# A change to a kernel

A Trainium2 kernel in raw Bass. Each change is traced through the code before it is run; then its result is given, and at the end why.

## The inputs

From the reference program:

~~~python
kernel_name = 'mk_decoder_preln_d1_seqx_r8_c2bf46'
~~~

The reference program's inputs, by name, type and shape:

~~~text
x: float32 [64, 64, 256]
ctx_2048: float32 [64, 64, 256]
L0_attn_wqkv: float32 [768, 256]
L0_attn_wg: float32 [256, 256]
L0_attn_wo: float32 [256, 256]
L0_attn_gn_weight: float32 [4]
L0_attn_gn_bias: float32 [4]
L0_xattn_Wq: float32 [256, 256]
L0_xattn_bq: float32 [256]
L0_xattn_Wk: float32 [256, 256]
L0_xattn_bk: float32 [256]
L0_xattn_Wv: float32 [256, 256]
L0_xattn_bv: float32 [256]
L0_xattn_Wo: float32 [256, 256]
L0_xattn_bo: float32 [256]
L0_ffn_w_gate: float32 [16, 256]
L0_ffn_wg: float32 [16, 256, 176]
L0_ffn_wu: float32 [16, 256, 176]
L0_ffn_wd: float32 [16, 176, 256]
L0_ffn_sg: float32 [256, 352]
L0_ffn_su: float32 [256, 352]
L0_ffn_sd: float32 [352, 256]
~~~

## The kernel

This version passes the check below. Parts that the changes do not touch are left out, as marked.

~~~python
from collections import namedtuple
from contextlib import ExitStack
import numpy as np
import concourse.bass as bass
from concourse import mybir
F32 = mybir.dt.float32
BF16 = mybir.dt.bfloat16
I32 = mybir.dt.int32
U32 = mybir.dt.uint32
ALU = mybir.AluOpType
ACT = mybir.ActivationFunctionType
AX_X = mybir.AxisListType.X
P = 128
BATCH, SEQ, D = 64, 64, 256
TOKENS = BATCH * SEQ
NT = TOKENS // P
KC = D // P
RH, RD = 4, 64
ROT = RD // 2
XH, XD = 16, 16
E, TOPK, INNER = 16, 4, 176
HI = INNER // 2
SH = 2 * INNER
SHC = [(0, 128), (128, 128), (256, 96)]
# ... lines 25 to 38 left out
def tile_at(n, c):
    return Tile(2 * n + c, n + c // 2, c % 2)
def constants():
# ... lines 42 to 46 left out
    scale = base[None, :] ** ((t - SEQ // 2) / f(512.0))[:, None]
    scale = np.concatenate([scale, scale], axis=-1)
# ... lines 49 to 57 left out
    decay = np.stack([np.where(own, g ** np.maximum(lag, 0).astype(f), f(0)) for g in gamma], axis=1)
# ... lines 59 to 75 left out
def build(nc, io, out, rows_dram):
    with ExitStack() as ctx:
        def sb(name, shape, dt=F32):
            return ctx.enter_context(nc.sbuf_tensor(name, shape, dt))
# ... lines 80 to 84 left out
        w_o = sb("w_o", [P, KC, D])
# ... lines 86 to 89 left out
        w_sg = sb("w_sg", [P, KC, SH])
        w_su = sb("w_su", [P, KC, SH])
        w_sd = sb("w_sd", [P, len(SHC), D])
# ... lines 93 to 96 left out
        ident = sb("ident", [P, P])
        head_mean = sb("head_mean", [P, P])
        before_f = sb("before_f", [P, P])
        before = sb("before", [P, P], BF16)
        ones = sb("ones", [P, P], BF16)
        small = sb("small", [P, 64])
        expert_no, region0, minus_half, eye3 = small[:, 0:16], small[:, 16:32], small[:, 32:36], small[0:3, 36:39]
# ... lines 104 to 113 left out
        xin = pair("xin", [P, D])
        ctx_t = pair("ctx_t", [P, KC, P])
        x1 = pair("x1", [P, D])
        x2 = pair("x2", [P, D])
        xn1 = sb("xn1", [P, D])
        xn2 = sb("xn2", [P, D])
        row3 = pair("row3", [P, RW])
        xn3 = [r[:, 0:D] for r in row3]
        token_no = sb("token_no", [P, NT])
        stats = [sb(f"stats{s}", [P, 6]) for s in range(3)]
# ... lines 124 to 129 stand in the diff
        cos_part = sb("cos_part", [P, 2, P])
        sin_part = sb("sin_part", [P, 2, P])
        qk_rot = sb("qk_rot", [P, 2, P])
        k_pass = sb("k_pass", [P, P])
        q_rot = sb("q_rot", [P, RH, P])
# ... lines 135 to 141 stand in the diff
        gvar = sb("gvar", [P, 4])
        grstd = sb("grstd", [P, 4])
        gscale = sb("gscale", [P, 4])
        gshift = sb("gshift", [P, 4])
# ... lines 146 to 153 left out
        my = sb("my", [P, KC, P])
# ... lines 155 to 164 left out
        attn_n = sb("attn_n", [P, D])
        attn_t = sb("attn_t", [P, KC, P])
# ... lines 167 to 180 left out
        sh_a = sb("sh_a", [P, len(SHC), P])
        x3 = pair("x3", [P, D])
# ... lines 183 to 193 left out
        def carve(t, widths):
            flat, lists, at = t[:, :, :].rearrange("p a b -> p (a b)"), [], 0
            for number, cols in widths:
                lists.append([flat[:, at + q * cols:at + (q + 1) * cols] for q in range(number)])
                at += number * cols
# ... lines 199 to 205 left out
        tile_tmp = sb("tile_tmp", [P, NET])
        two = sb("two", [P, 1])
        bank = [ctx.enter_context(nc.psum_tensor(f"bank{b}", [P, 512], F32)) for b in range(8)]
# ... lines 209 to 220 stand in the diff
        xin_in = [sem(f"xin_in{p}") for p in range(2)]
        ctx_in = [sem(f"ctx_in{p}") for p in range(2)]
        scat_done = [sem(f"scat_done{p}") for p in range(2)]
        xe_in = [sem(f"xe_in{b}") for b in range(XB)]
        x3_done = [sem(f"x3_done{p}") for p in range(2)]
# ... lines 226 to 233 left out
        def stage_tiles(n, c):
            peeled = type(n) is int
            return [tile_at(n, c - s) if not peeled or 0 <= c - s < NT else None for s in range(STAGES)]
        def through(n, c, s):
            t = tile_at(n, c - s).t + 1
            return min(max(t, 0), NT) if type(n) is int else t
        def at(T, op, *more):
            if T:
                op(T, *more)
        def past(eng, s, v):
            if type(v) is int and v <= 0:
                return
            eng.wait_ge(s, v)
        def alone(eng, s, v):
            if type(v) is int and v <= 0:
                return
            eng.wait_ge(s, v)
            eng.sem_inc(S["passed"], 1)
# ... lines 252 to 259 left out
        def _(sp):
            def load_x(T):
                past(sp, S["x1_out"], T.t - 1)
                sp.dma_start(xin[T.p][:, :], io["x"][bass.ds(T.t * P, P), :]).then_inc(xin_in[T.p], 16)
            def load_ctx(T):
# ... lines 265 to 278 left out
            for dst, src in ((w_xq, "w_xq"), (w_xkv, "w_xkv"), (w_xo, "w_xo"), (w_route, "w_route"), (w_sg, "w_sg"), (w_su, "w_su")):
                sp.dma_start(flat(dst[:, :, :]), io[src]).then_inc(S["weights_in"], 16)
            for j, (r0, rows) in enumerate(SHC):
                sp.dma_start(w_sd[0:rows, j, :], io["w_sd"][r0:r0 + rows, :]).then_inc(S["weights_in"], 16)
# ... lines 283 to 291 left out
            def store_x3(T):
                sp.wait_ge(S["xall_out"], T.t + 1)
                sp.dma_start(out[bass.ds(T.t * P, P), :], x3[T.p][:, :]).then_inc(x3_done[T.p], 16)
# ... lines 295 to 303 stand in the diff
                if peeled and LOOPS <= c - LOOP0 - 2 * LOOPS + LOOPS < E:
                    load_expert(c - LOOP0 - LOOPS)
            steps(sp, step)
            for p in range(2):
                sp.wait_ge(scat_done[p], 16 * TOPK * NT // 2)
# ... lines 309 to 323 left out
            for p in range(2):
                sp.wait_ge(x3_done[p], 16 * NT // 2)
        @block.gpsimd
        def _(pl):
            nc.gpsimd.memset(q_rot[:, :, :], 0.0)
            nc.gpsimd.memset(q_pass[:, :, :], 0.0)
# ... lines 330 to 338 stand in the diff
                past(pl, S["qrot_out"], T.t)
                nc.gpsimd.tensor_tensor(qk_rot[:, :, :], cos_part[:, :, :], sin_part[:, :, :], ALU.add
                                        ).then_inc(S["rot_out"], 1)
            def values(T, q):
                pl.wait_ge(S["prob_out"], T.t + 1)
                past(pl, S["attn_out"], QCH * T.t + q - 1)
# ... lines 345 to 347 left out
                nc.gpsimd.tensor_tensor(o, pr.unsqueeze(2).to_broadcast([P, QH, XD, XH]),
                                        vv.unsqueeze(1).to_broadcast([P, QH, XD, XH]), ALU.mult).then_inc(S["av_out"], 1)
            def tanh_part(T):
                pl.wait_ge(S["rec_out"], T.t + 1)
                past(pl, S["mish_out"], T.t)
                nc.gpsimd.tensor_tensor(th_g[:, :], n_g[:, :], rec_g[:, :], ALU.mult).then_inc(S["th_out"], 1)
            def group_affine(T):
                pl.wait_ge(S["gvar_out"], T.t + 1)
                past(pl, S["y_out"], T.t)
                nc.gpsimd.tensor_tensor(grstd[:, :], gvar[:, :], minus_half, ALU.pow).then_inc(S["pchain"], 1)
                pl.wait_ge(S["pchain"], 3 * T.t + 1)
                nc.gpsimd.tensor_tensor(gscale[:, :], grstd[:, :], gn_w[:, :], ALU.mult).then_inc(S["pchain"], 1)
                pl.wait_ge(S["pchain"], 3 * T.t + 2)
                nc.gpsimd.tensor_tensor(grstd[:, :], moments[:, 0:4], gscale[:, :], ALU.mult).then_inc(S["pchain"], 1)
                pl.wait_ge(S["pchain"], 3 * T.t + 3)
                nc.gpsimd.tensor_tensor(gshift[:, :], gn_b[:, :], grstd[:, :], ALU.subtract).then_inc(S["gaff_out"], 1)
            def gate(T):
                pl.wait_ge(S["y_out"], T.t + 1)
                pl.wait_ge(S["mish_out"], T.t + 1)
                nc.gpsimd.tensor_tensor(my[:, :, :], mish[:, :].rearrange("p (k t) -> p k t", k=KC), y_sb[:, :, :],
                                        ALU.mult).then_inc(S["my_out"], 1)
            def scatter(T):
                alone(pl, S["rows_out"], T.t + 1)
                for k in range(TOPK):
                    pl.indirect_dma_start(rows_dram, bass.IndirectOffsetOnAxis(ap=row_u[T.p][:, k:k + 1], axis=0),
# ... lines 373 to 390 stand in the diff
                alone(pl, xe_in[b], 16 * (turn + 1))
                nc.gpsimd.tensor_copy(token[b][:, :], xe[b][:, D + E:RW])
                nc.gpsimd.tensor_copy(weight[b][:, :], xe[b][:, bass.ds(e + D, 1)]).then_inc(S["meta_out"], 1)
            def add_rows(j, b):
                alone(pl, S["add_done"], 16 * j)
                alone(pl, S["ey_out"], j + 1)
                pl.indirect_dma_start(out, bass.IndirectOffsetOnAxis(ap=token[b][:, :], axis=0), ye[b % 2], None,
                                      compute_op=ALU.add).then_inc(S["add_done"], 16)
            pl.wait_ge(S["tab_out"], 1)
            pl.wait_ge(S["dump_in"], 16)
            for p in range(2):
                pl.wait_ge(x3_done[p], 16 * NT // 2)
# ... lines 403 to 412 left out
        def _(act):
            def copy_t(T, dst, ready, done):
                act.wait_ge(ready, T.t + 1)
                nc.scalar.activation(dst.rearrange("p a b -> p (a b)"), bank[0][:, 0:D], ACT.Copy).then_inc(done, 1)
            def kv_copy(T):
# ... lines 418 to 420 left out
            def route_exp(T):
                act.wait_ge(S["lmax_out"], T.t + 1)
                nc.scalar.activation(exp_l[:, :], bank[3][:, 0:E], ACT.Exp, bias=neg_max[:, 0:1],
                                     accum_out=sum_l[:, 0:1]).then_inc(S["expl_out"], 1)
            def value_copy(T):
# ... lines 426 to 428 left out
            def pass_copy(T):
# ... lines 430 to 434 left out
            def rot_copy(T):
                act.wait_ge(S["rot_out"], T.t + 1)
                for h in range(RH):
                    r = slice(ROT * h, ROT * h + ROT)
                    last = nc.scalar.activation(q_rot[r, h, :], qk_rot[r, 0, :], ACT.Copy)
                last.then_inc(S["qrot_out"], 1)
            def gate_exp(T):
                act.wait_ge(S["gm_out"], T.t + 1)
                past(act, S["ng_out"], T.t)
                nc.scalar.activation(e_g[:, :], gm[:, :], ACT.Exp).then_inc(S["eg_out"], 1)
            def gate_rec(T):
                act.wait_ge(S["ng_out"], T.t + 1)
                nc.scalar.activation(ln_g[:, :], n_g[:, :], ACT.Ln, bias=two[:, 0:1]).then_inc(S["achain"], 1)
                act.wait_ge(S["achain"], T.t + 1)
                past(act, S["th_out"], T.t)
                nc.scalar.activation(rec_g[:, :], ln_g[:, :], ACT.Exp, scale=-1.0).then_inc(S["rec_out"], 1)
            def shared_silu(T):
                act.wait_ge(S["sg_ps"], T.t + 1)
                past(act, S["sha_out"], T.t)
# ... lines 454 to 463 stand in the diff
                nc.scalar.activation(prob[T.p][:, :], score_sub[:, :], ACT.Exp).then_inc(S["prob_out"], 1)
            def group_norm(T):
                act.wait_ge(S["gaff_out"], T.t + 1)
                past(act, S["my_out"], T.t)
                for j in range(4):
                    last = nc.scalar.activation(
                        y_sb[:, j // 2, SEQ * (j % 2):SEQ * (j % 2) + SEQ], bank[6][:, SEQ * j:SEQ * j + SEQ],
                        ACT.Identity, bias=gshift[:, j:j + 1], scale=gscale[:, j:j + 1])
                last.then_inc(S["y_out"], 1)
            act.wait_ge(S["consts"], 1)
# ... lines 474 to 494 stand in the diff
                past(act, S["egu_ps"], j - 1)
                nc.scalar.activation(xeT[p].rearrange("p a b -> p (a b)"), bank[p][:, 0:D], ACT.Copy).then_inc(S["eT_sb"], 1)
            def silu(j, p):
                act.wait_ge(S["egu_ps"], j + 1)
                past(act, S["ea_out"], j - 1)
                nc.scalar.activation(he[p], bank[2 + p][:, 0:INNER], ACT.Silu).then_inc(S["eh_out"], 1)
            def weigh(j, b):
                act.wait_ge(S["ey_ps"], j + 1)
                act.wait_ge(S["meta_out"], j + 1)
                past(act, S["add_done"], 16 * (j - 1))
                nc.scalar.activation(ye[b % 2], bank[6 + b % 2][:, 0:D], ACT.Copy, scale=weight[b][:, 0:1]
# ... lines 506 to 516 left out
            groups(act, NET // XB - 1, lambda n, j, b: expert_step(n, j, b, first=type(j) is int and j == 0), XB)
            for b in range(XB):
                expert_step(NET // XB - 1, NET - XB + b, b, turn=b < XB - 2, up=b < XB - 1)
            weigh(NET - 1, XB - 1)
        @block.tensor
        def _(pe):
            pe.wait_ge(S["tables_in"], 16 * 10)
            pe.wait_ge(S["ret_weights_in"], 16 * 4)
# ... lines 525 to 532 stand in the diff
                    last = nc.tensor.transpose(bank[0][:, k * P:(k + 1) * P], src[:, k * P:(k + 1) * P], ident[:, :])
# ... lines 534 to 539 stand in the diff
                for k in range(KC):
                    mm(bank[5][:, 0:D], xT2[:, k, :], w_xq[:, k, :], start=(k == 0), stop=False)
                add_bias(bank[5][:, 0:D], 0, D, True).then_inc(S["q_ps"], 1)
            def keys_values(T):
                pe.wait_ge(ctx_in[T.p], 16 * (T.half + 1))
                for k in range(KC):
                    mm(bank[6][:, :], ctx_t[T.p][:, k, :], w_xkv[:, k, :], start=(k == 0), stop=False)
                add_bias(bank[6][:, :], D, 2 * D, True).then_inc(S["kv_ps"], 1)
            def logits(T):
                pe.wait_ge(S["xT3_sb"], T.t + 1)
                for k in range(KC):
                    last = mm(bank[3][:, 0:E], xT3[:, k, :], w_route[:, k, :], start=(k == 0), stop=(k == KC - 1))
                last.then_inc(S["logit_ps"], 1)
            def rot_in(T):
                pe.wait_ge(S["xT1_sb"], T.t + 1)
                for f in range(4):
                    for k in range(KC):
                        last = mm(bank[1][:, f * P:(f + 1) * P], w_qk[:, k, f, :], xT1[:, k, :], start=(k == 0), stop=(k == KC - 1))
                last.then_inc(S["qk_ps"], 1)
            def pass_in(T):
                for f in range(2):
                    for k in range(KC):
                        mm(bank[2][:, f * P:(f + 1) * P], w_qk[:, k, 4 + f, :], xT1[:, k, :], start=(k == 0), stop=(k == KC - 1))
                for k in range(KC):
                    last = mm(bank[2][:, D:2 * D], xT1[:, k, :], w_v[:, k, :], start=(k == 0), stop=(k == KC - 1))
                last.then_inc(S["pv_ps"], 1)
            def gate_in(T):
                past(pe, S["mish_out"], T.t)
                for f in range(KC):
                    for k in range(KC):
                        last = mm(bank[4][:, f * P:(f + 1) * P], w_g[:, k, f * P:(f + 1) * P], xT1[:, k, :],
                                  start=(k == 0), stop=(k == KC - 1))
                last.then_inc(S["g_ps"], 1)
            def cross_out(T):
# ... lines 574 to 580 stand in the diff
                mm(bank[3][:, E:2 * E], ones[:, :], chosen[:, :], start=True, stop=True).then_inc(S["rank_ps"], 1)
            def ret_scores(T):
                pe.wait_ge(S["qrot_out"], T.t + 1)
                pe.wait_ge(S["pass_out"], T.t + 1)
                mm(bank[3][:, :], qk_rot[:, 1, :], q_rot[:, :, :].rearrange("p h t -> p (h t)"), start=True, stop=False)
                mm(bank[3][:, :], k_pass[:, :], q_pass[:, :, :].rearrange("p h t -> p (h t)"), start=False,
                   stop=True).then_inc(S["sc_ps"], 1)
            def shared_in(T, w, b, done):
                pe.wait_ge(S["xT3_sb"], T.t + 1)
                for j, (r0, rows) in enumerate(SHC):
                    for k in range(KC):
                        last = mm(bank[b][0:rows, j * P:(j + 1) * P], w[:, k, r0:r0 + rows], xT3[:, k, :],
                                  start=(k == 0), stop=(k == KC - 1))
                last.then_inc(done, 1)
            def retain(T):
                pe.wait_ge(S["att_out"], T.t + 1)
                pe.wait_ge(S["v_out"], T.t + 1)
                for h in range(RH):
                    last = mm(bank[6][RD * (h % 2):RD * (h % 2) + RD, (h // 2) * P:(h // 2 + 1) * P],
                              v_sb[:, h * RD:(h + 1) * RD], att_t[:, h * P:(h + 1) * P], start=True, stop=True)
                last.then_inc(S["ret_ps"], 1)
            def group_moments(T):
                pe.wait_ge(S["sums_out"], T.t + 1)
                mm(bank[3][:, 0:8], head_mean[:, :], sums[:, :], start=True, stop=True).then_inc(S["stat_ps"], 1)
# ... lines 605 to 674 stand in the diff
            pe.wait_ge(S["tab_out"], 1)
            def e_turn(j, turn, b):
                p = b % 2
                pe.wait_ge(xe_in[b], 16 * (turn + 1))
                past(pe, S["eT_sb"], j - 1)
                for k in range(KC):
                    last = nc.tensor.transpose(bank[p][:, k * P:(k + 1) * P], xe[b][:, k * P:(k + 1) * P], ident[:, :])
                last.then_inc(S["eT_ps"], 1)
            def expert_of(j):
                return pe.value_load(table[0:1, 0, bass.ds(j, 1)], min_val=0, max_val=E - 1)
            def e_up(j, e, p):
                pe.wait_ge(S["eT_sb"], j + 1)
                past(pe, S["ea_out"], j - 1)
                for k in range(KC):
                    last = mm(bank[2 + p][:, 0:2 * INNER], xeT[p][:, k, :],
                              w_gu[:, bass.ds(e, 1), k, :].rearrange("p e n -> p (e n)"), start=(k == 0), stop=(k == KC - 1))
                last.then_inc(S["egu_ps"], 1)
            def e_turn2(j, p):
                pe.wait_ge(S["ea_out"], j + 1)
                past(pe, S["eaT_sb"], j - 1)
                for k in range(2):
                    last = nc.tensor.transpose(bank[4 + p][0:HI, k * P:(k + 1) * P], ae[p][:, k * HI:(k + 1) * HI], ident[:, :])
                last.then_inc(S["eaT_ps"], 1)
            def e_down(j, e, p):
                pe.wait_ge(S["eaT_sb"], j + 1)
                past(pe, S["ey_out"], j - 1)
                for k in range(2):
                    last = mm(bank[6 + p][:, 0:D], aeT[p][:, k, :],
# ... lines 703 to 729 left out
        def _(dve):
# ... lines 731 to 744 left out
            link(v.scalar_tensor_tensor(out=bias_r[:, :], in0=bias_mid[:, :], scalar=eye3[:, 1:2], in1=bias_r[:, :],
                                        op0=ALU.mult, op1=ALU.add))
            link(v.scalar_tensor_tensor(out=bias_parts[:, :], in0=bias_lo[:, :], scalar=eye3[:, 2:3], in1=bias_r[:, :],
                                        op0=ALU.mult, op1=ALU.add))
# ... lines 749 to 753 left out
            v.tensor_copy(padding[:, D + E:RW], small[:, 57:58]).then_inc(S["padding_out"], 1)
            v.memset(chosen[:, :], 0.0).then_inc(S["prep"], 1)
            ch = {k: sem(f"chain_{k}") for k in ("ln1", "ln2", "ln3", "gn", "top", "rows", "soft")}
# ... lines 757 to 784 stand in the diff
                    dve.wait_ge(S["kv_out"], T.t + 1)
                past(dve, S["score_out"], QCH * T.t + q - 1)
                qq = bank[5][:, q * QH * XD:(q + 1) * QH * XD].rearrange("p (h d) -> p h d", d=XD)
                kk = kv[T.p][:, 0:D].rearrange("p (g d) -> p g d", d=XD)
                v.tensor_tensor(prod[:, q % 2, :].rearrange("p (h g d) -> p h g d", h=QH, g=XH),
                                qq.unsqueeze(2).to_broadcast([P, QH, XH, XD]),
                                kk.unsqueeze(1).to_broadcast([P, QH, XH, XD]), ALU.mult).then_inc(S["prod_out"], 1)
            def q_sum(T, q):
# ... lines 793 to 796 left out
            def soft_max(T):
                dve.wait_ge(S["score_out"], QCH * (T.t + 1))
                s3 = scores[:, :].rearrange("p (h g) -> p h g", g=XH)
                v.tensor_reduce(score_max[:, :], s3, AX_X, ALU.max).then_inc(ch["soft"], 1)
# ... lines 801 to 804 left out
            def soft_sum(T):
# ... lines 806 to 810 left out
            def a_sum(T, q):
# ... lines 812 to 815 left out
            def a_norm(T):
# ... lines 817 to 822 left out
            def rotate(T):
# ... lines 824 to 827 left out
                v.tensor_tensor(sin_part[:, :, :], b3[:, 2:4, :], rot_tab[:, 2:4, :], ALU.mult).then_inc(S["rot_parts"], 1)
            def gate_min(T):
                dve.wait_ge(S["g_ps"], T.t + 1)
                past(dve, S["eg_out"], T.t)
                v.tensor_scalar(gm[:, :], bank[4][:, 0:D], 18.0, None, ALU.min).then_inc(S["gm_out"], 1)
            def gate_n(T):
                dve.wait_ge(S["eg_out"], T.t + 1)
                past(dve, S["th_out"], T.t)
                v.scalar_tensor_tensor(out=n_g[:, :], in0=e_g[:, :], scalar=2.0, in1=e_g[:, :], op0=ALU.add,
                                       op1=ALU.mult).then_inc(S["ng_out"], 1)
            def gate_mish(T):
                dve.wait_ge(S["th_out"], T.t + 1)
                past(dve, S["my_out"], T.t)
                v.tensor_tensor(mish[:, :], bank[4][:, 0:D], th_g[:, :], ALU.mult).then_inc(S["mish_out"], 1)
# ... lines 842 to 852 stand in the diff
                past(dve, S["gaff_out"], T.t)
                v.tensor_copy(moments[:, :], bank[3][:, 0:8]).then_inc(c, 1)
                dve.wait_ge(c, 2 * T.t + 1)
                v.scalar_tensor_tensor(out=neg_msq[:, :], in0=moments[:, 0:4], scalar=-1.0, in1=moments[:, 0:4],
                                       op0=ALU.mult, op1=ALU.mult).then_inc(c, 1)
# ... lines 858 to 869 stand in the diff
            def route_top(T):
                c = ch["top"]
                prob_l = row3[T.p][:, D:D + E]
                dve.wait_ge(S["expl_out"], T.t + 1)
                v.reciprocal(rec_l[:, :], sum_l[:, :]).then_inc(c, 1)
                dve.wait_ge(c, 6 * T.t + 1)
                v.tensor_scalar(prob_l, exp_l[:, :], rec_l[:, 0:1], None, ALU.mult).then_inc(c, 1)
                v.tensor_copy(row3[T.p][:, D + E:RW], token_no[:, bass.ds(T.t, 1)]).then_inc(c, 1)
                alone(dve, c, 6 * T.t + 3)
# ... lines 879 to 882 left out
                v.tensor_tensor(pick[:, :, :], expert_no.unsqueeze(1).to_broadcast([P, TOPK, E]),
                                idx8[:, 0:TOPK].unsqueeze(2).to_broadcast([P, TOPK, E]), ALU.is_equal).then_inc(c, 1)
# ... lines 885 to 888 left out
            def route_rows(T):
                c = ch["rows"]
                dve.wait_ge(S["rank_ps"], T.t + 1)
                v.tensor_tensor(row_of[:, :], bank[3][:, 0:E], row_base[:, :], ALU.add).then_inc(c, 1)
                dve.wait_ge(c, 4 * T.t + 1)
                v.tensor_tensor(row_base[:, :], bank[3][:, E:2 * E], row_base[:, :], ALU.add).then_inc(c, 1)
                v.tensor_tensor(pick_row[:, :, :], pick[:, :, :], row_of[:, :].unsqueeze(1).to_broadcast([P, TOPK, E]),
                                ALU.mult).then_inc(c, 1)
                dve.wait_ge(c, 4 * T.t + 3)
                v.tensor_reduce(row_f[:, :], pick_row[:, :, :], AX_X, ALU.add).then_inc(c, 1)
                past(dve, scat_done[T.p], 16 * TOPK * T.half)
                dve.wait_ge(c, 4 * T.t + 4)
                v.tensor_copy(row_u[T.p][:, :], row_f[:, :]).then_inc(S["rows_out"], 1)
            def shared_mul(T):
                dve.wait_ge(S["shs_out"], T.t + 1)
                dve.wait_ge(S["su_ps"], T.t + 1)
# ... lines 905 to 950 stand in the diff
            link(v.tensor_tensor(cnt[:, 0:E], row_base[:, :], region0, ALU.subtract))
            link(v.memset(cnt[:, E:E + 1], 0.0))
            link(v.tensor_scalar(cnt[:, :], cnt[:, :], float(P - 1), None, ALU.add))
# ... lines 954 to 957 left out
            link(v.tensor_tensor_scan(cum[:, :], row0[:, :], cnt[:, :], 0.0, ALU.mult, ALU.add))
            link(v.tensor_tensor(cnt[:, :], cum[:, :], cnt[:, :], ALU.subtract))
            link(v.tensor_scalar(row0[:, :], small[:, 40:40 + NX], float(REG), None, ALU.mult))
# ... lines 961 to 1032 left out
~~~

## The check

Each version is built for the chip and then run in the instruction-level simulator with its race detector on. The run must end, and the outputs must be finite and agree with the reference within bounds. A version can fail by a data race, a semaphore race, a deadlock, NaN or inf, wrong values, a read of memory that it has not written, or a refusal by the build. The simulator fills memory that was never written with NaN and refuses most reads of bytes that still belong to an earlier tile. The race detector takes semaphore waits and drains, with what follows from them, as order. Queue order serves between TensorE's matmuls and transposes, except in the row-tile case below; on another engine it does not order a compute instruction's write after an earlier compute instruction's read, whatever the distance. It also counts as data races, when nothing orders them, two engines on one PSUM bank and 32-partition quadrant, reads included; two matmuls from different row tiles of one tiling mode into one bank and quadrant; and two Pool instructions in which different Q7 cores both read or both write the same 16 partitions, the cores being counted from each operand's start partition. A wait on an engine's compute instruction covers its earlier compute instructions. Most reads of SBUF or PSUM bytes last written under another tensor's name are refused, padding included.

## Change 1, to the kernel above

~~~diff
--- before.py
+++ after.py
@@ -124,6 +124,7 @@
         mv = [sb(f"mv{s}", [P, 2]) for s in range(3)]
         var_eps = [sb(f"var_eps{s}", [P, 1]) for s in range(3)]
         rstd = [sb(f"rstd{s}", [P, 1]) for s in range(3)]
+        ln_bias = [sb(f"ln_bias{s}", [P, 1]) for s in range(3)]
         xT1 = sb("xT1", [P, KC, P])
         xT2 = sb("xT2", [P, KC, P])
         xT3 = sb("xT3", [P, KC, P])
@@ -135,7 +136,7 @@
         q_pass = sb("q_pass", [P, RH, P])
         v_sb = sb("v_sb", [P, D])
         att_t = sb("att_t", [P, RH * P])
-        ret_sq = sb("ret_sq", [P, D])
+        ret_terms = sb("ret_terms", [P, 2, D])
         sums = sb("sums", [P, 8])
         moments = sb("moments", [P, 8])
         neg_msq = sb("neg_msq", [P, 4])
@@ -209,12 +210,12 @@
         names = """passed tables_in ret_weights_in weights_in bias_in consts prep
             ln1_var ln1_rstd ln1_out ln2_var ln2_rstd ln2_out ln3_var ln3_rstd ln3_out
             xT1_ps xT1_sb xT2_ps xT2_sb xT3_ps xT3_sb
-            qk_ps pv_ps g_ps rot_parts rot_out qrot_out pass_out v_out sc_ps att_out ret_ps sq_out sums_out stat_ps
+            qk_ps pv_ps g_ps rot_parts rot_out qrot_out pass_out v_out sc_ps att_out ret_ps sums_out stat_ps
             gvar_out gaff_out y_out gm_out eg_out ng_out rec_out th_out mish_out my_out wo_ps x1_out
             q_ps kv_ps kv_out prod_out score_out sub_out prob_out psum_out prec_out
             av_out attn_out attnn_out aT_ps aT_sb xo_ps x2_out
             logit_ps expl_out lmax_out top_out chosen_out rank_ps rows_out
-            sg_ps su_ps shs_out sha_out shd_ps xall_out chain pchain achain
+            sg_ps su_ps shs_out sha_out shd_ps xall_out chain pchain achain ln_chain0 ln_chain1 ln_chain2
             expert_w0 tail_out tab_out padding_in padding_out fill_out meta_out add_done dump_in
             eT_ps eT_sb egu_ps eh_out ea_out eaT_ps eaT_sb ey_ps ey_out""".split()
         S = {n: sem(n) for n in names}
@@ -295,9 +296,9 @@
             def step(n, c):
                 peeled = type(n) is int
                 T = stage_tiles(n, c)
-                if not peeled or c + 1 < NT:
-                    load_x(tile_at(n, c + 1))
-                at(T[0], load_ctx)
+                if not peeled or c > 0:
+                    at(T[0], load_x)
+                at(T[1], load_ctx)
                 at(T[4], store_x3)
                 if not peeled and c == LOOP0:
                     load_expert(n)
@@ -330,9 +331,14 @@
             nc.gpsimd.memset(padding[:, :], 0.0).then_inc(S["padding_in"], 1)
             nc.gpsimd.memset(ones[:, :], 1.0).then_inc(S["consts"], 1)
             pl.wait_ge(S["tables_in"], 16 * 10)
-            def rstd_of(T, s, ready, done):
+            def ln_scale(T, s, ready, done, used):
                 pl.wait_ge(ready, T.t + 1)
-                nc.gpsimd.tensor_tensor(rstd[s][:, :], var_eps[s][:, :], minus_half[:, 0:1], ALU.pow).then_inc(done, 1)
+                past(pl, used, T.t)
+                nc.gpsimd.tensor_tensor(rstd[s][:, :], var_eps[s][:, :], minus_half[:, 0:1], ALU.pow
+                                        ).then_inc(S[f"ln_chain{s}"], 1)
+                alone(pl, S[f"ln_chain{s}"], T.t + 1)
+                nc.gpsimd.tensor_scalar(ln_bias[s][:, :], mv[s][:, 0:1], rstd[s][:, 0:1], -1.0, ALU.mult, ALU.mult
+                                        ).then_inc(done, 1)
             def rot_sum(T):
                 pl.wait_ge(S["rot_parts"], T.t + 1)
                 past(pl, S["sc_ps"], T.t)
@@ -373,18 +379,18 @@
                                           row3[T.p][:, :], None).then_inc(scat_done[T.p], 16)
             def step(n, c):
                 T = stage_tiles(n, c)
+                at(T[1], rot_sum)
+                at(T[3], values, 0)
+                at(T[2], ln_scale, 1, S["ln2_var"], S["ln2_rstd"], S["ln2_out"])
+                at(T[3], values, 1)
+                at(T[3], values, 2)
+                at(T[0], ln_scale, 0, S["ln1_var"], S["ln1_rstd"], S["ln1_out"])
+                at(T[3], values, 3)
                 at(T[1], tanh_part)
-                at(T[3], rstd_of, 2, S["ln3_var"], S["ln3_rstd"])
+                at(T[4], scatter)
                 at(T[1], group_affine)
+                at(T[3], ln_scale, 2, S["ln3_var"], S["ln3_rstd"], S["ln3_out"])
                 at(T[1], gate)
-                at(T[0], rstd_of, 0, S["ln1_var"], S["ln1_rstd"])
-                at(T[2], values, 0)
-                at(T[1], rstd_of, 1, S["ln2_var"], S["ln2_rstd"])
-                at(T[2], values, 1)
-                at(T[2], values, 2)
-                at(T[0], rot_sum)
-                at(T[2], values, 3)
-                at(T[4], scatter)
             steps(pl, step)
             def row_meta(j, turn, b):
                 e = pl.value_load(table[0:1, 0, bass.ds(j, 1)], min_val=0, max_val=E - 1)
@@ -454,10 +460,40 @@
                 nc.scalar.activation(sh_s[:, 0:2, :], bank[1][:, 0:2 * P].rearrange("p (a b) -> p a b", a=2), ACT.Silu)
                 nc.scalar.activation(sh_s[0:96, 2, :], bank[1][0:96, 2 * P:3 * P], ACT.Silu).then_inc(S["shs_out"], 1)
                 nc.scalar.preload_act_table_set("natural_log_exp_and_others")
-            def square(T):
+            def group_sums(T):
                 act.wait_ge(S["ret_ps"], T.t + 1)
-                past(act, S["sums_out"], T.t)
-                nc.scalar.activation(ret_sq[:, :], bank[6][:, 0:D], ACT.Square).then_inc(S["sq_out"], 1)
+                past(act, S["stat_ps"], T.t)
+                for k, f in enumerate((ACT.Copy, ACT.Square)):
+                    for j in range(4):
+                        cols = slice(SEQ * j, SEQ * j + SEQ)
+                        last = nc.scalar.activation(ret_terms[:, k, cols], bank[6][:, cols], f,
+                                                    accum_out=sums[:, 4 * k + j:4 * k + j + 1])
+                last.then_inc(S["sums_out"], 1)
+            def normalise(T, s, src, dst):
+                act.wait_ge(S[f"ln{s + 1}_rstd"], T.t + 1)
+                nc.scalar.activation(dst, src, ACT.Identity, bias=ln_bias[s][:, 0:1], scale=rstd[s][:, 0:1]
+                                     ).then_inc(S[f"ln{s + 1}_out"], 1)
+            def ln1_out(T):
+                past(act, S["xT1_ps"], T.t)
+                normalise(T, 0, xin[T.p][:, :], xn1[:, :])
+            def ln2_out(T):
+                past(act, S["xT2_ps"], T.t)
+                normalise(T, 1, x1[T.p][:, :], xn2[:, :])
+            def ln3_out(T):
+                past(act, scat_done[T.p], 16 * TOPK * T.half)
+                normalise(T, 2, x2[T.p][:, :], xn3[T.p])
+            def residual1(T):
+                act.wait_ge(S["wo_ps"], T.t + 1)
+                past(act, S["xo_ps"], T.t - 1)
+                nc.scalar.activation(x1[T.p][:, :], bank[7][:, 0:D], ACT.Copy).then_inc(S["x1_out"], 1)
+            def residual2(T):
+                act.wait_ge(S["xo_ps"], T.t + 1)
+                past(act, S["shd_ps"], T.t - 1)
+                nc.scalar.activation(x2[T.p][:, :], bank[7][:, 0:D], ACT.Copy).then_inc(S["x2_out"], 1)
+            def residual3(T):
+                act.wait_ge(S["shd_ps"], T.t + 1)
+                past(act, x3_done[T.p], 16 * T.half)
+                nc.scalar.activation(x3[T.p][:, :], bank[7][:, 0:D], ACT.Copy).then_inc(S["xall_out"], 1)
             def soft_exp(T):
                 act.wait_ge(S["sub_out"], T.t + 1)
                 past(act, S["av_out"], QCH * (T.t - 1))
@@ -474,21 +510,27 @@
             nc.scalar.preload_act_table_set("natural_log_exp_and_others")
             def step(n, c):
                 T = stage_tiles(n, c)
+                at(T[4], route_exp)
+                at(T[4], shared_silu)
+                at(T[2], residual1)
+                at(T[2], ln2_out)
+                at(T[2], copy_t, xT2[:, :, :], S["xT2_ps"], S["xT2_sb"])
+                at(T[1], gate_rec)
+                at(T[2], kv_copy)
+                at(T[1], rot_copy)
+                at(T[1], value_copy)
+                at(T[1], pass_copy)
+                at(T[4], residual3)
+                at(T[0], ln1_out)
+                at(T[1], group_sums)
+                at(T[3], copy_t, attn_t[:, :, :], S["aT_ps"], S["aT_sb"])
+                at(T[0], copy_t, xT1[:, :, :], S["xT1_ps"], S["xT1_sb"])
+                at(T[3], residual2)
                 at(T[1], group_norm)
+                at(T[3], ln3_out)
                 at(T[3], copy_t, xT3[:, :, :], S["xT3_ps"], S["xT3_sb"])
                 at(T[2], soft_exp)
-                at(T[3], shared_silu)
-                at(T[0], copy_t, xT1[:, :, :], S["xT1_ps"], S["xT1_sb"])
-                at(T[3], route_exp)
-                at(T[1], copy_t, xT2[:, :, :], S["xT2_ps"], S["xT2_sb"])
-                at(T[1], kv_copy)
-                at(T[0], value_copy)
-                at(T[0], pass_copy)
-                at(T[0], rot_copy)
                 at(T[0], gate_exp)
-                at(T[2], copy_t, attn_t[:, :, :], S["aT_ps"], S["aT_sb"])
-                at(T[0], gate_rec)
-                at(T[0], square)
             steps(act, step)
             def xT_out(j, p):
                 act.wait_ge(S["eT_ps"], j + 1)
@@ -525,8 +567,9 @@
             pe.wait_ge(S["prep"], 1)
             mm = nc.tensor.matmul
             def bank_free(n, *users):
-                for s, v in users if type(n) is int else users[:1]:
-                    past(pe, s, v)
+                for user in users if type(n) is int else users[:1]:
+                    for s, v in user:
+                        past(pe, s, v)
             def turn(T, src, ready, done):
                 pe.wait_ge(ready, T.t + 1)
                 for k in range(KC):
@@ -534,6 +577,8 @@
                 last.then_inc(done, 1)
             def add_bias(dst, c0, cols, stop):
                 return mm(dst, ones[0:3, :], bias_parts[:, c0:c0 + cols], start=False, stop=stop)
+            def add_rows(dst, x):
+                return mm(dst, ident[:, :], x[:, :], start=False, stop=True)
             def queries(T):
                 pe.wait_ge(S["xT2_sb"], T.t + 1)
                 past(pe, S["prod_out"], QCH * T.t)
@@ -574,7 +619,8 @@
                 pe.wait_ge(S["aT_sb"], T.t + 1)
                 for k in range(KC):
                     mm(bank[7][:, 0:D], attn_t[:, k, :], w_xo[:, k, :], start=(k == 0), stop=False)
-                add_bias(bank[7][:, 0:D], 3 * D, D, True).then_inc(S["xo_ps"], 1)
+                add_bias(bank[7][:, 0:D], 3 * D, D, False)
+                add_rows(bank[7][:, 0:D], x1[T.p]).then_inc(S["xo_ps"], 1)
             def ranks(T):
                 pe.wait_ge(S["chosen_out"], T.t + 1)
                 mm(bank[3][:, 0:E], before[:, :], chosen[:, :], start=True, stop=True)
@@ -605,70 +651,69 @@
             def shared_out(T):
                 pe.wait_ge(S["sha_out"], T.t + 1)
                 for j, (r0, rows) in enumerate(SHC):
-                    last = mm(bank[7][:, 0:D], sh_a[0:rows, j, :], w_sd[0:rows, j, :], start=(j == 0), stop=(j == len(SHC) - 1))
-                last.then_inc(S["shd_ps"], 1)
+                    mm(bank[7][:, 0:D], sh_a[0:rows, j, :], w_sd[0:rows, j, :], start=(j == 0), stop=False)
+                add_rows(bank[7][:, 0:D], x2[T.p]).then_inc(S["shd_ps"], 1)
             def ret_out(T):
                 pe.wait_ge(S["my_out"], T.t + 1)
                 for k in range(KC):
-                    last = mm(bank[7][:, 0:D], my[:, k, :], w_o[:, k, :], start=(k == 0), stop=(k == KC - 1))
-                last.then_inc(S["wo_ps"], 1)
+                    mm(bank[7][:, 0:D], my[:, k, :], w_o[:, k, :], start=(k == 0), stop=False)
+                add_rows(bank[7][:, 0:D], xin[T.p]).then_inc(S["wo_ps"], 1)
             def step(n, c):
                 T = stage_tiles(n, c)
-                if type(n) is int and c == 1:
+                if type(n) is int and c == 2:
                     pe.wait_ge(S["weights_in"], 16 * 9)
-                def read(name, stage, this_step=False):
-                    return S[name], through(n, c if this_step else c - 1, stage)
+                def read(names, stage, this_step=False):
+                    return [(S[name], through(n, c if this_step else c - 1, stage)) for name in names.split()]
+                if T[2]:
+                    bank_free(n, read("y_out", 1), read("kv_out", 2))
+                    keys_values(T[2])
+                if T[4]:
+                    bank_free(n, read("expl_out", 3), read("gvar_out", 1), read("att_out", 1), read("rows_out", 4))
+                    ranks(T[4])
+                    bank_free(n, read("pass_out", 1), read("sha_out", 4))
+                    shared_in(T[4], w_su, 2, S["su_ps"])
+                if T[2]:
+                    bank_free(n, read("xT3_sb", 3), read("xT1_sb", 0), read("aT_sb", 3), read("xT2_sb", 2))
+                    turn(T[2], xn2, S["ln2_out"], S["xT2_ps"])
+                    queries(T[2])
+                if T[1]:
+                    bank_free(n, read("sha_out", 4, True), read("pass_out", 1))
+                    pass_in(T[1])
+                if T[4]:
+                    bank_free(n, read("x1_out", 1), read("x2_out", 3), read("xall_out", 4))
+                    shared_out(T[4])
+                if T[1]:
+                    bank_free(n, read("rows_out", 4, True), read("expl_out", 3), read("gvar_out", 1), read("att_out", 1))
+                    ret_scores(T[1])
+                    bank_free(n, read("kv_out", 2, True), read("y_out", 1))
+                    retain(T[1])
                 if T[3]:
-                    bank_free(n, read("xall_out", 3), read("x1_out", 1), read("x2_out", 3))
+                    bank_free(n, read("xT2_sb", 2, True), read("xT3_sb", 3), read("xT1_sb", 0), read("aT_sb", 3))
+                    turn(T[3], attn_n, S["attnn_out"], S["aT_ps"])
+                if T[1]:
+                    bank_free(n, read("att_out", 1, True), read("rows_out", 4, True), read("expl_out", 3), read("gvar_out", 1))
+                    group_moments(T[1])
+                if T[0]:
+                    bank_free(n, read("aT_sb", 3, True), read("xT2_sb", 2, True), read("xT3_sb", 3), read("xT1_sb", 0))
+                    turn(T[0], xn1, S["ln1_out"], S["xT1_ps"])
+                if T[3]:
+                    bank_free(n, read("xall_out", 4, True), read("x1_out", 1), read("x2_out", 3))
                     cross_out(T[3])
+                if T[0]:
+                    bank_free(n, read("shs_out", 3), read("rot_parts", 0))
+                    rot_in(T[0])
+                    gate_in(T[0])
+                if T[3]:
+                    bank_free(n, read("xT1_sb", 0, True), read("aT_sb", 3, True), read("xT2_sb", 2, True), read("xT3_sb", 3))
+                    turn(T[3], xn3[T[3].p], S["ln3_out"], S["xT3_ps"])
                 if T[1]:
-                    bank_free(n, read("att_out", 0), read("rows_out", 4), read("expl_out", 3), read("gvar_out", 1))
-                    group_moments(T[1])
-                if T[3]:
-                    bank_free(n, read("aT_sb", 2), read("xT2_sb", 1), read("xT1_sb", 0), read("xT3_sb", 3))
-                    turn(T[3], xn3[T[3].p], S["ln3_out"], S["xT3_ps"])
-                    bank_free(n, read("rot_parts", 0), read("shs_out", 3))
-                    shared_in(T[3], w_sg, 1, S["sg_ps"])
-                if T[0]:
-                    bank_free(n, read("xT3_sb", 3, True), read("aT_sb", 2), read("xT2_sb", 1), read("xT1_sb", 0))
-                    turn(T[0], xn1, S["ln1_out"], S["xT1_ps"])
-                if T[1]:
-                    bank_free(n, read("x2_out", 3, True), read("xall_out", 3), read("x1_out", 1))
+                    bank_free(n, read("x2_out", 3, True), read("xall_out", 4, True), read("x1_out", 1))
                     ret_out(T[1])
                 if T[3]:
-                    bank_free(n, read("pass_out", 0), read("sha_out", 3))
-                    shared_in(T[3], w_su, 2, S["su_ps"])
-                    bank_free(n, read("gvar_out", 1, True), read("att_out", 0), read("rows_out", 4), read("expl_out", 3))
+                    bank_free(n, read("gvar_out", 1, True), read("att_out", 1, True), read("rows_out", 4, True), read("expl_out", 3))
                     logits(T[3])
-                if T[1]:
-                    bank_free(n, read("y_out", 0), read("kv_out", 1))
-                    keys_values(T[1])
-                if T[4]:
-                    bank_free(n, read("expl_out", 3, True), read("gvar_out", 1, True), read("att_out", 0), read("rows_out", 4))
-                    ranks(T[4])
-                if T[0]:
-                    bank_free(n, read("shs_out", 3, True), read("rot_parts", 0))
-                    rot_in(T[0])
-                if T[1]:
-                    bank_free(n, read("xT1_sb", 0, True), read("xT3_sb", 3, True), read("aT_sb", 2), read("xT2_sb", 1))
-                    turn(T[1], xn2, S["ln2_out"], S["xT2_ps"])
-                    queries(T[1])
-                if T[0]:
-                    bank_free(n, read("sha_out", 3, True), read("pass_out", 0))
-                    pass_in(T[0])
-                if T[3]:
-                    bank_free(n, read("x1_out", 1, True), read("x2_out", 3, True), read("xall_out", 3))
-                    shared_out(T[3])
-                if T[0]:
-                    gate_in(T[0])
-                    bank_free(n, read("rows_out", 4, True), read("expl_out", 3, True), read("gvar_out", 1, True), read("att_out", 0))
-                    ret_scores(T[0])
-                if T[2]:
-                    bank_free(n, read("xT2_sb", 1, True), read("xT1_sb", 0, True), read("xT3_sb", 3, True), read("aT_sb", 2))
-                    turn(T[2], attn_n, S["attnn_out"], S["aT_ps"])
-                if T[0]:
-                    bank_free(n, read("kv_out", 1, True), read("y_out", 0))
-                    retain(T[0])
+                    bank_free(n, read("rot_parts", 0, True), read("shs_out", 3))
+                    shared_in(T[3], w_sg, 1, S["sg_ps"])
             steps(pe, step)
             pe.wait_ge(S["expert_w0"], 2 * 16 * E)
             pe.wait_ge(S["xall_out"], NT)
@@ -757,28 +802,20 @@
             def ln_stats(s, src, done, name, T):
                 c = ch[name]
                 v.bn_stats(stats[s][:, :], src).then_inc(c, 1)
+                alone(dve, S[f"{name}_rstd"], T.t)
                 alone(dve, c, 2 * T.t + 1)
                 v.bn_aggr(mv[s][:, :], stats[s][:, :]).then_inc(c, 1)
                 dve.wait_ge(c, 2 * T.t + 2)
                 v.tensor_scalar(var_eps[s][:, :], mv[s][:, 1:2], EPS, None, ALU.add).then_inc(done, 1)
-            def ln_out(T, s, src, dst, ready, done):
-                dve.wait_ge(ready, T.t + 1)
-                v.tensor_scalar(dst, src, mv[s][:, 0:1], rstd[s][:, 0:1], ALU.subtract, ALU.mult).then_inc(done, 1)
             def ln1_in(T):
                 alone(dve, xin_in[T.p], 16 * (T.half + 1))
                 ln_stats(0, xin[T.p][:, :], S["ln1_var"], "ln1", T)
-            def ln1_out(T):
-                ln_out(T, 0, xin[T.p][:, :], xn1[:, :], S["ln1_rstd"], S["ln1_out"])
-            def ln2_out(T):
-                ln_out(T, 1, x1[T.p][:, :], xn2[:, :], S["ln2_rstd"], S["ln2_out"])
-            def ln3_out(T):
-                past(dve, scat_done[T.p], 16 * TOPK * T.half)
-                ln_out(T, 2, x2[T.p][:, :], xn3[T.p][:, :], S["ln3_rstd"], S["ln3_out"])
-            def residual1(T):
-                dve.wait_ge(S["wo_ps"], T.t + 1)
-                v.tensor_tensor(x1[T.p][:, :], bank[7][:, 0:D], xin[T.p][:, :], ALU.add).then_inc(S["x1_out"], 1)
+            def ln2_in(T):
                 dve.wait_ge(S["x1_out"], T.t + 1)
                 ln_stats(1, x1[T.p][:, :], S["ln2_var"], "ln2", T)
+            def ln3_in(T):
+                dve.wait_ge(S["x2_out"], T.t + 1)
+                ln_stats(2, x2[T.p][:, :], S["ln3_var"], "ln3", T)
             def q_prod(T, q):
                 if q == 0:
                     dve.wait_ge(S["q_ps"], T.t + 1)
@@ -842,11 +879,6 @@
             def decay(T):
                 dve.wait_ge(S["sc_ps"], T.t + 1)
                 v.tensor_tensor(att_t[:, :], bank[3][:, :], decay_tab[:, :], ALU.mult).then_inc(S["att_out"], 1)
-            def ret_sums(T):
-                dve.wait_ge(S["sq_out"], T.t + 1)
-                v.tensor_reduce(sums[:, 0:4], bank[6][:, 0:D].rearrange("p (a s) -> p a s", s=SEQ), AX_X, ALU.add)
-                v.tensor_reduce(sums[:, 4:8], ret_sq[:, :].rearrange("p (a s) -> p a s", s=SEQ), AX_X, ALU.add
-                                ).then_inc(S["sums_out"], 1)
             def ret_var(T):
                 c = ch["gn"]
                 dve.wait_ge(S["stat_ps"], T.t + 1)
@@ -858,12 +890,6 @@
                 dve.wait_ge(c, 2 * T.t + 2)
                 v.scalar_tensor_tensor(out=gvar[:, :], in0=moments[:, 4:8], scalar=EPS, in1=neg_msq[:, :],
                                        op0=ALU.add, op1=ALU.add).then_inc(S["gvar_out"], 1)
-            def residual2(T):
-                dve.wait_ge(S["xo_ps"], T.t + 1)
-                v.tensor_tensor(x2[T.p][:, :], bank[7][:, 0:D], x1[T.p][:, :], ALU.add).then_inc(S["x2_out"], 1)
-            def ln3_in(T):
-                dve.wait_ge(S["x2_out"], T.t + 1)
-                ln_stats(2, x2[T.p][:, :], S["ln3_var"], "ln3", T)
             def route_max(T):
                 dve.wait_ge(S["logit_ps"], T.t + 1)
                 v.tensor_reduce(neg_max[:, :], bank[3][:, 0:E], AX_X, ALU.max, negate=True).then_inc(S["lmax_out"], 1)
@@ -905,46 +931,36 @@
                 v.tensor_tensor(sh_a[:, 0:2, :], bank[2][:, 0:2 * P].rearrange("p (a b) -> p a b", a=2), sh_s[:, 0:2, :], ALU.mult)
                 v.tensor_tensor(sh_a[0:96, 2, :], bank[2][0:96, 2 * P:3 * P], sh_s[0:96, 2, :], ALU.mult
                                 ).then_inc(S["sha_out"], 1)
-            def residual3(T):
-                dve.wait_ge(S["shd_ps"], T.t + 1)
-                past(dve, x3_done[T.p], 16 * T.half)
-                v.tensor_tensor(x3[T.p][:, :], bank[7][:, 0:D], x2[T.p][:, :], ALU.add).then_inc(S["xall_out"], 1)
             def step(n, c):
                 T = stage_tiles(n, c)
+                at(T[2], ln2_in)
+                at(T[1], gate_n)
+                at(T[4], route_top)
+                at(T[3], soft_sum)
+                at(T[3], a_sum, 0)
+                at(T[4], route_rows)
+                at(T[4], shared_mul)
+                at(T[0], ln1_in)
+                at(T[3], a_sum, 1)
+                at(T[2], q_prod, 0)
+                at(T[2], q_prod, 1)
+                at(T[3], a_sum, 2)
+                at(T[2], q_sum, 0)
+                at(T[1], decay)
+                at(T[3], a_sum, 3)
                 at(T[2], q_prod, 2)
-                at(T[1], ret_sums)
-                at(T[3], residual2)
-                at(T[3], ln3_in)
+                at(T[3], a_norm)
                 at(T[2], q_sum, 1)
                 at(T[1], ret_var)
                 at(T[2], q_sum, 2)
                 at(T[1], gate_mish)
-                at(T[3], ln3_out)
+                at(T[3], ln3_in)
                 at(T[2], q_prod, 3)
-                at(T[0], ln1_in)
+                at(T[0], rotate)
                 at(T[2], q_sum, 3)
-                at(T[0], ln1_out)
                 at(T[2], soft_max)
-                at(T[4], route_top)
-                at(T[1], residual1)
+                at(T[0], gate_min)
                 at(T[3], route_max)
-                at(T[2], soft_sum)
-                at(T[2], a_sum, 0)
-                at(T[3], shared_mul)
-                at(T[1], ln2_out)
-                at(T[4], route_rows)
-                at(T[0], rotate)
-                at(T[2], a_sum, 1)
-                at(T[1], q_prod, 0)
-                at(T[1], q_prod, 1)
-                at(T[2], a_sum, 2)
-                at(T[1], q_sum, 0)
-                at(T[2], a_sum, 3)
-                at(T[0], gate_min)
-                at(T[2], a_norm)
-                at(T[0], decay)
-                at(T[0], gate_n)
-                at(T[3], residual3)
             steps(dve, step)
             dve.wait_ge(S["rows_out"], NT)
             v.tensor_copy(tail_i[0:1, :], row_base[0:1, :]).then_inc(S["tail_out"], 1)
~~~

### Trace

1. The diff in order.
 - Tensors: `ln_bias[s]` is added, and `ret_sq` becomes `ret_terms` [P, 2, D].
 - Semaphores: `sq_out` goes, and `ln_chain0..2` arrive.
 - SP: `load_x` moves from tile c+1 to T[0], and `load_ctx` to T[1].
 - Pool: `rstd_of` becomes `ln_scale`, with a `used` wait and a second instruction; the step order changes.
 - ACT: it gains `group_sums`, the normalisations and the three residual evacuations; its order changes.
 - PE: `bank_free` takes lists, `add_rows` puts the residual into bank 7, and the schedule is rewritten.
 - DVE: it loses the moved blocks, gains a `_rstd` wait in `ln_stats`, and is reordered.

2. SP. At c = 0 nothing loads x. The earlier version loaded tile c+1 at step c, so tile 0 must come from the preamble, which is left out. From c = 1 on, `load_x(T)` waits `x1_out >= T.t - 1`, which means residual1 of tile T-2. That follows `wo_ps` of T-2, whose last matmul is the new reader of `xin`. For T = 2 the wait is 1, so tile 0 has been consumed. DVE and ACT reads of tile T-2 precede that matmul. `load_ctx(T[1])` at step c feeds `keys_values(T[2])` at step c+1.

3. LayerNorm. Could `bn_aggr` overwrite `mv` while Pool reads it? `alone(dve, S[f"{name}_rstd"], T.t)` comes first, and that increment sits on the `ln_bias` instruction, which also covers the `pow` read of `var_eps`. Could Pool overwrite `rstd` or `ln_bias` under ACT? `past(pl, used, T.t)` waits for the previous normalise. Between Pool's own two instructions stands `alone(pl, S[f"ln_chain{s}"], T.t + 1)`. The formula gives -mean·rstd, and Identity gives x·rstd - mean·rstd, as before. `stats` is protected by the wait at 2T+2 on the previous `bn_aggr`.

4. `xn1`, `xn2` and `xn3`. Writes wait `xT1_ps >= T.t`, `xT2_ps >= T.t` and `scat_done[p] >= 64*half`. `route_top` still writes `row3` columns D onward with no wait of its own. It waits `expl_out(T)`, which follows logits, xT3 and ACT's `ln3_out` after the scatter wait, so it is ordered.

5. `group_sums`. Eight ACT instructions read bank 6 and write `sums` columns 0-3 (Copy) and 4-7 (Square), the layout `ret_var` uses. `past(act, S["stat_ps"], T.t)` lets PE finish the old `sums`; it also implies the earlier ACT writes of `ret_terms` ended. `last` covers the earlier ones. The Trainium skill's ScalarE table page says the accumulator output sums fp32 results along the free dimension and works whichever table is read. Copy is a cheap function present in every set, and Square was used in this place before.

6. Residuals in PSUM. `add_rows` multiplies `ident` by `x1`, `x2` or `xin` with `start=False`, after a first matmul with `start=True` in bank 7 over the same 256 columns. By the Trainium skill's PSUM page this accumulates. No other group opens in bank 7 between, and operands are F32 in SBUF. `x1[p]` is rewritten after `xo_ps >= T.t - 1`: tile T-2's cross_out has read it. `x2[p]` has the same with `shd_ps`. DVE's `bn_stats` of tile T-2 lies upstream of those matmuls.

7. Banks, where the loop takes only `users[:1]`. The first user must be the previous occupant.
 - Bank 0: xT2, aT, xT1, xT3. The waits are xT3 (c-1), xT2, aT, xT1. This closes.
 - Bank 1: rot_in waits `shs_out` through(c-1, 3), tile c-4, which is T[4], and its silu runs this step. shared_in then waits `rot_parts` this step.
 - Bank 2: su waits `pass_out` (c-1); pass_in waits `sha_out` this step.
 - Bank 3: ranks waits `expl_out` (tile c-4), ret_scores `rows_out`, group_moments `att_out`, logits `gvar_out`.
 - Bank 6: keys_values waits `y_out` (c-1), retain `kv_out`.
 - Bank 7: shared_out waits `x1_out` of tile c-2, cross_out `xall_out`, ret_out `x2_out`.
 - Bank 4 has `mish_out`, bank 5 `prod_out`.
 Every predecessor is first in its list, and peeled steps take all, clamped to 0..32.

8. Single buffers spanning a step. `xT3` of T[4] is read by su at step c; the next xT3 transpose follows on PE, and `copy_t` waits `xT3_ps`. `xT1` is read by pass_in(T[1]) before `turn(T[0], xn1)`. `my` is rewritten after `y_out(T)`, which follows `stat_ps(T)` and therefore the earlier ret_out. `v_sb` and `k_pass` are rewritten after `pv_ps(T)`, behind the previous retain and ret_scores.

9. Deadlock, a middle step. ACT opens with route_exp, silu and residual1, all on work of step c-1. ln2_out needs DVE's first entry and Pool's third, whose predecessors need only older work. PE's ranks needs route_top, third on DVE; pass_in needs shared_mul, which needs silu and su. ln1_out needs Pool past `values(2)`, which needs `attn_out >= 4T+1`, `a_sum 0`, earlier on DVE than ln1_in. Decay needs q_prod 0 and 1 (queries, kv_copy) and `a_sum 2` (values 2). retain, group_sums, a_norm, aT and group_moments follow in one order on all queues. gate_in waits `mish_out` of T[1]; gate_mish stands after ret_var, whose moments PE already issued. ln3_in follows cross_out and residual2; Pool's ln_scale 2 follows group_affine, whose gvar comes earlier on DVE. group_norm, then gate, then ret_out and logits close the step. No cycle appears.

10. First and last trips. At c = 0 only T[0] work runs, and every threshold clamps to 0. `weights_in` is waited at c = 2, where w_xkv and w_xq are first used; c = 1 uses w_v and w_o, under `ret_weights_in`. At c = 35 only T[4] remains, and ACT ends with residual3. PE then waits `xall_out >= NT`, now ACT's, and `tab_out`, which covers DVE's last reads of banks 2 and 3.

11. Semaphores and space. `ln_chain{s}` is incremented and waited by Pool alone, one per tile. `x1_out`, `x2_out` and `xall_out` each have one incrementing engine. SBUF growth is about 1 KiB per partition; the total is not printed. The hidden wait lines of kv_copy, rotate and a_norm keep their relative stage offsets as far as printed names show.

12. Weighing. No fault was found. The riskiest access is PE's read of `xin`, `x1` and `x2` a stage after they were filled; `past(sp, S["x1_out"], T.t - 1)`, `past(act, S["xo_ps"], T.t - 1)` and `past(act, S["shd_ps"], T.t - 1)` close it. Residual doubt lies in the preamble's tile-0 load and in Copy with an accumulator output. The forecast is a pass.

Verdict before the run: it passes the check (chance of passing: 84 in 100).

### Result

The version passed the check.

## Why change 1 passed

A near version failed with a data race:

~~~text
PsumBankConflict: PSUM bank conflict (core 0): Activation READ(bank7) and the earlier DVE READ(bank7) both use PSUM bank 7, partitions 0-31, and nothing orders them: the earlier instruction is DVE instruction #32 and engine Activation is only synchronized with DVE instructions through #31.
Prior Instruction I-4844 : DVE BNStats wait:S[wo_ps]>=1 out=[dt.float32@stats1_set:[[6, 128], [1, 6]]] in=[dt.float32@bank7_set:[[512, 128], [1, 256]]]  update:S[chain_ln2]++1
Current Instruction I-1787 : ACT Activation wait:S[wo_ps]>=1 out=[dt.float32@x10_set:[[256, 128], [1, 256]]] in=[dt.float32@bank7_set:[[512, 128], [1, 256]], 0, 1, 0] func=ActivationFunctionType.Copy  update:S[x1_out]++1
~~~

From that version to this one:

~~~diff
--- before.py
+++ after.py
@@ -681,5 +681,5 @@
                     pass_in(T[1])
                 if T[4]:
-                    bank_free(n, read("x1_out ln2_var", 1), read("x2_out ln3_var", 3), read("xall_out", 4))
+                    bank_free(n, read("x1_out", 1), read("x2_out", 3), read("xall_out", 4))
                     shared_out(T[4])
                 if T[1]:
@@ -698,5 +698,5 @@
                     turn(T[0], xn1, S["ln1_out"], S["xT1_ps"])
                 if T[3]:
-                    bank_free(n, read("xall_out", 4, True), read("x1_out ln2_var", 1), read("x2_out ln3_var", 3))
+                    bank_free(n, read("xall_out", 4, True), read("x1_out", 1), read("x2_out", 3))
                     cross_out(T[3])
                 if T[0]:
@@ -708,5 +708,5 @@
                     turn(T[3], xn3[T[3].p], S["ln3_out"], S["xT3_ps"])
                 if T[1]:
-                    bank_free(n, read("x2_out ln3_var", 3, True), read("xall_out", 4, True), read("x1_out ln2_var", 1))
+                    bank_free(n, read("x2_out", 3, True), read("xall_out", 4, True), read("x1_out", 1))
                     ret_out(T[1])
                 if T[3]:
@@ -812,9 +812,9 @@
                 ln_stats(0, xin[T.p][:, :], S["ln1_var"], "ln1", T)
             def ln2_in(T):
-                dve.wait_ge(S["wo_ps"], T.t + 1)
-                ln_stats(1, bank[7][:, 0:D], S["ln2_var"], "ln2", T)
+                dve.wait_ge(S["x1_out"], T.t + 1)
+                ln_stats(1, x1[T.p][:, :], S["ln2_var"], "ln2", T)
             def ln3_in(T):
-                dve.wait_ge(S["xo_ps"], T.t + 1)
-                ln_stats(2, bank[7][:, 0:D], S["ln3_var"], "ln3", T)
+                dve.wait_ge(S["x2_out"], T.t + 1)
+                ln_stats(2, x2[T.p][:, :], S["ln3_var"], "ln3", T)
             def q_prod(T, q):
                 if q == 0:
~~~

The likeliest place to break was bank 7, where each residual sum now ends in PSUM and the first two are wanted by two engines: ACT to copy them out, DVE for its statistics. In the passing version ACT alone reads it, the residual sums in `residual1`, `residual2` and `residual3`. DVE's `ln2_in` has `dve.wait_ge(S["x1_out"], T.t + 1)` and takes its statistics from `x1[T.p][:, :]` in SBUF; `ln3_in` does the same with `x2_out` and `x2`.

The near version had `ln2_in` wait `wo_ps` and read `bank[7][:, 0:D]`. ACT's `residual1` waits the same `wo_ps`, so one matmul released both readers. The message names that pair: I-4844, `BNStats` with `wait:S[wo_ps]>=1`, and I-1787, `Activation` with the same wait, both on bank 7, partitions 0-31. The near `ln3_in` with `xo_ps` was built alike; no message names it.

The deciding rule is the check's: two engines on one bank and quadrant conflict when nothing orders them, reads included. The Trainium skill's PSUM page says the same of the chip: a ScalarE read against a VectorE read raised the collision error and mostly returned wrong data. The `x1_out` wait puts DVE after ACT's read, and DVE then leaves the bank alone.

The trace in hindsight. The forecast was right. Step 11 has one false clause, that `rotate` keeps its relative stage offset: `rotate` stays at T[0], while `rot_sum`, which reads its `cos_part` and `sin_part`, moves from T[0] to T[1]. The pass shows that this did no harm. The pass rests on step 7's bank order and step 6's accumulation, but neither asked the question the near run raises: whether a second engine reads bank 7 after `wo_ps` or `xo_ps`. Step 7 gave bank 7's waits as `x1_out`, `xall_out` and `x2_out` without showing that ACT is the only reader, which the `x1` and `x2` sources of `ln2_in` and `ln3_in` settle.

Steps 2 and 12 left tile 0's load to an unseen preamble, step 11 left waits in `kv_copy`, `rotate` and `a_norm` to hidden lines, and step 10 assumed which weights `ret_weights_in` covers. The pass settles these, and Copy with an accumulator output, for the simulator only.

To carry over. When a change moves a sum into PSUM and gives its evacuation to another engine, list every engine that reads that bank after the producing matmul and find the wait that orders each pair, reads against reads included.
